# A change to a kernel

A Trainium2 kernel in raw Bass. Each change is traced through the code before it is run; then its result is given, and at the end why.

## The inputs

From the reference program:

~~~python
kernel_name = 'mk_sandwich_d2_jaxref_r8_501cb5'
~~~

The reference program's inputs, by name, type and shape:

~~~text
L0_attn_inputs: float32 [8, 1024, 128]
L0_attn_W_Q: float32 [128, 1024]
L0_attn_W_K: float32 [128, 1024]
L0_attn_W_V: float32 [128, 1024]
L0_attn_W_fc: float32 [1024, 128]
L0_attn_gamma: float32 [128]
L0_attn_beta: float32 [128]
L0_ffn_w1_w: float32 [512, 128]
L0_ffn_w1_s: float32 [512]
L0_ffn_w2_w: float32 [512, 128]
L0_ffn_w2_s: float32 [512]
L0_ffn_h1_w: float32 [512, 512]
L0_ffn_h1_s: float32 [512]
L0_ffn_h2_w: float32 [512, 512]
L0_ffn_h2_s: float32 [512]
L0_ffn_w3_w: float32 [128, 512]
L0_ffn_w3_s: float32 [128]
L1_attn_Wqkv: float32 [384, 128]
L1_attn_bqkv: float32 [384]
L1_attn_Wgate: float32 [128, 128]
L1_attn_bgate: float32 [128]
L1_attn_Wout: float32 [128, 128]
L1_attn_bout: float32 [128]
L1_attn_pos_bias: float32 [68, 16]
L1_attn_offsets: int32 [68]
L1_ffn_w1_w: float32 [512, 128]
L1_ffn_w1_s: float32 [512]
L1_ffn_w2_w: float32 [512, 128]
L1_ffn_w2_s: float32 [512]
L1_ffn_h1_w: float32 [512, 512]
L1_ffn_h1_s: float32 [512]
L1_ffn_h2_w: float32 [512, 512]
L1_ffn_h2_s: float32 [512]
L1_ffn_w3_w: float32 [128, 512]
L1_ffn_w3_s: float32 [128]
~~~

## The kernel

This version passes the check below. Parts that the changes do not touch are left out, as marked.

~~~python
import numpy as np
from contextlib import ExitStack
import concourse.bass as bass
from concourse import mybir
F32 = mybir.dt.float32
F32R = mybir.dt.float32r
I32 = mybir.dt.int32
ALU = mybir.AluOpType
ACT = mybir.ActivationFunctionType
AX = mybir.AxisListType
P = 128
B, N, D = 8, 1024, 128
# ... lines 13 to 30 left out
class Norm:
    def __init__(self, nc, buffers, sem, tag):
# ... lines 33 to 37 left out
        self.rstd_ready = sem(f"{tag}_rstd_ready")
# ... lines 39 to 45 left out
    def root(self, pool, minus_half):
        pool.wait_ge(self.moments_done, NT)
        self.nc.gpsimd.tensor_scalar(self.var_eps[:, :], self.mean_var[:, :, 1], EPS, None,
                                     ALU.add).then_inc(self.eps_added, 1)
        pool.wait_ge(self.eps_added, 1)
        self.nc.gpsimd.tensor_tensor(self.rstd[:, :], self.var_eps[:, :], minus_half,
                                     ALU.pow).then_inc(self.rstd_ready, 1)
    def apply(self, dve, out, src, done, tiles=range(NT)):
        dve.wait_ge(self.moments_done, NT)
        dve.wait_ge(self.rstd_ready, 1)
# ... lines 56 to 91 left out
def linear_attention(nc, x_in, x_out, W_Q, W_K, W_VT, W_fc, gamma, beta, c_ident, c_headcol, c_headsel):
    with ExitStack() as ctx:
# ... lines 94 to 104 left out
        minus_half = sb("minus_half", [P, NT])
# ... lines 106 to 120 left out
        norm_in_bufs = norm_buffers(sb, "norm_in")
        norm_sum_bufs = norm_buffers(sb, "norm_sum")
        norm_out_bufs = norm_buffers(sb, "norm_out")
        def program(sem, others):
            norm_in = Norm(nc, norm_in_bufs, sem, "norm_in")
# ... lines 126 to 131 left out
            constants_ready = sem("constants_ready")
# ... lines 133 to 157 left out
            def head_dve(dve, s):
                dve.wait_ge(x_loaded, 16)
                norm_in.statistics(fresh)
                norm_in.moments(dve)
                norm_in.apply(dve, xn[s], fresh, xn_ready)
# ... lines 163 to 192 left out
            def tail_pool(pool):
                norm_sum.root(pool, minus_half[:, :])
                norm_out.root(pool, minus_half[:, :])
# ... lines 196 to 198 left out
            def set_up():
                with nc.Block() as block:
# ... lines 201 to 213 left out
                    def _(pool):
                        nc.gpsimd.memset(minus_half[:, :], -0.5).then_inc(constants_ready, 1)
                        for i in range(2):
                            nc.gpsimd.memset(xn[i][:, :, D:D + 1], 1.0).then_inc(constants_ready, 1)
                        pool.wait_ge(constants_ready, 3)
                        norm_in.root(pool, minus_half[:, :])
# ... lines 220 to 259 left out
            def turn(k, s, has_head=True, has_tail=True):
                with nc.Block() as block:
# ... lines 262 to 270 left out
                    def _(pool):
                        if has_tail:
                            tail_pool(pool)
                        if has_head:
                            norm_in.root(pool, minus_half[:, :])
# ... lines 276 to 452 left out
def feed_forward(nc, tag, x_in, x_out, w1t, w1s, w2t, w2s, h1t, h1s, h2t, h2s, w3t, w3s, c_ident):
    with ExitStack() as ctx:
# ... lines 455 to 464 left out
        minus_half = sb("minus_half", [P, NT])
# ... lines 466 to 475 left out
        norm_in_bufs = norm_buffers(sb, "norm_in")
        norm_out_bufs = norm_buffers(sb, "norm_out")
        def program(sem, others):
            norm_in = Norm(nc, norm_in_bufs, sem, "norm_in")
# ... lines 480 to 482 left out
            constants_ready = sem("constants_ready")
# ... lines 484 to 537 left out
            def head_step(dve, s, i):
                if i == 0:
                    dve.wait_ge(x_loaded, 16)
                    norm_in.statistics(fresh, first)
                elif i == 1:
                    norm_in.statistics(fresh, second)
                elif i == 2:
                    norm_in.moments(dve)
                elif i == 3:
                    norm_in.apply(dve, xn, fresh, xn_ready, first)
                elif i == 4:
                    norm_in.apply(dve, xn, fresh, xn_ready, second)
# ... lines 550 to 567 left out
            def set_up():
                with nc.Block() as block:
# ... lines 570 to 585 left out
                    def _(pool):
                        nc.gpsimd.memset(minus_half[:, :], -0.5).then_inc(constants_ready, 1)
                        pool.wait_ge(constants_ready, 1)
                        norm_in.root(pool, minus_half[:, :])
# ... lines 590 to 611 left out
            def tail():
                with nc.Block() as block:
# ... lines 614 to 618 left out
                    def _(pool):
                        norm_out.root(pool, minus_half[:, :])
# ... lines 621 to 630 left out
            def turn(k, s, has_head=True, has_tail=True):
                with nc.Block() as block:
# ... lines 633 to 641 left out
                    def _(pool):
                        if has_head:
                            norm_in.root(pool, minus_half[:, :])
                        if has_tail:
                            norm_out.root(pool, minus_half[:, :])
# ... lines 647 to 758 left out
def window_attention(nc, x_in, x_out, WqkvT, bqkv, WgateT, bgate, WoutT, bout, pos_bias, offsets,
                     c_ident, c_dist, c_head_rows, c_turned, table):
    with ExitStack() as ctx:
# ... lines 762 to 773 left out
        minus_half = sb("minus_half", [P, NT])
# ... lines 775 to 808 left out
        norm_in_bufs = norm_buffers(sb, "norm_in")
        norm_out_bufs = norm_buffers(sb, "norm_out")
        def program(sem, others):
            norm_in = Norm(nc, norm_in_bufs, sem, "norm_in")
# ... lines 813 to 823 left out
            constants_ready = sem("constants_ready")
# ... lines 825 to 899 left out
            def head_step(dve, s, i, stored_before):
                pair = range(2 * (i % 6), 2 * (i % 6) + 2)
                if 0 <= i < 4:
                    if i == 0:
                        dve.wait_ge(x_loaded, 16)
                    norm_in.statistics(x[s], pair)
                elif i == 4:
                    norm_in.moments(dve)
                elif 6 <= i < 10:
                    if i == 6 and stored_before:
                        dve.wait_ge(stored, 16)
                    norm_in.apply(dve, xn, x[s], xn_ready, pair)
# ... lines 912 to 937 left out
                    nc.vector.tensor_tensor(
                        flat[:, 4 * c:4 * c + 4, 32 * g:32 * g + 32].rearrange("p t (i e) -> p t i e", i=GH),
                        bank[:, :, :, 0:HD], rden[:, :, :, :].broadcast_to([P, 4, GH, HD]),
                        ALU.mult).then_inc(divided, 1)
            def tail_gate(dve, s):
                divide(dve, NG - 1, 0, last_back_mm, last_rden_ready, last_flat_ready)
                dve.wait_ge(last_flat_ready, NC)
                nc.vector.tensor_tensor(flat[:, :, :], flat[:, :, :], gate[s][:, :, :], ALU.mult).then_inc(gated, 1)
            def tail_flat_t(pe):
                pe.wait_ge(gated, 1)
                for t in range(NT):
                    pe.transpose(ps[:, TR + t // 4, (t % 4) * P:(t % 4 + 1) * P], flat[:, t, :],
                                 ident[:, :]).then_inc(flat_t_mm, 1)
            def tail_act(act):
                for c in range(NC):
                    act.wait_ge(flat_t_mm, 4 * (c + 1))
                    nc.scalar.copy(flat_t[:, c * CH:(c + 1) * CH], ps[:, TR + c, :]).then_inc(flat_t_ready, 1)
            def tail_out(pe):
                for t in range(NT):
                    if t % 4 == 0:
                        pe.wait_ge(flat_t_ready, t // 4 + 1)
                    pe.matmul(ps[:, TR + t // 4, (t % 4) * D:(t % 4 + 1) * D], flat_t[:, t * P:(t + 1) * P],
                              wout[:, :], start=True, stop=True).then_inc(out_mm, 1)
            def tail_z(dve):
                for c in range(NC):
                    dve.wait_ge(out_mm, 4 * (c + 1))
                    nc.vector.tensor_tensor(z[:, 4 * c:4 * c + 4, :],
                                            ps[:, TR + c, :].rearrange("p (t d) -> p t d", t=4),
                                            bout_b[:, None, :].broadcast_to([P, 4, D]), ALU.add).then_inc(z_ready, 1)
            def tail_step(dve, s, i):
                pair = range(2 * (i % 6), 2 * (i % 6) + 2)
                if 0 <= i < 4:
                    if i == 0:
                        dve.wait_ge(z_ready, NC)
                    norm_out.statistics(z, pair)
                elif i == 4:
                    norm_out.moments(dve)
                elif 6 <= i < 10:
                    norm_out.apply(dve, z, z, z_normed, pair)
            def tail_pool(pool, s):
                norm_out.root(pool, minus_half[:, :])
                pool.wait_ge(z_normed, NT)
                nc.gpsimd.tensor_tensor(z[:, :, :], x[s][:, :, :], z[:, :, :], ALU.add).then_inc(y_ready, 1)
            def tail_store(sp, k):
                sp.wait_ge(y_ready, 1)
                sp.dma_start(rows(x_out, k), z[:, :, :]).then_inc(stored, 16)
            def set_up():
                with nc.Block() as block:
                    @block.sync
                    def _(sp):
                        sp.dma_start(x[0][:, :, :], rows(x_in, 0)).then_inc(x_loaded, 16)
                        sp.dma_start(raw[:, 0:3 * D], WqkvT).then_inc(w_in, 16)
                        sp.dma_start(raw[:, 3 * D:], WgateT).then_inc(w_in, 16)
                        sp.dma_start(wout[:, :], WoutT).then_inc(w_in, 16)
                        sp.dma_start(bq[:, :], bqkv[0:D].rearrange("(p a) -> p a", a=1)).then_inc(w_in, 16)
                        sp.dma_start(bk[:, :], bqkv[D:2 * D].rearrange("(p a) -> p a", a=1)).then_inc(w_in, 16)
                        sp.dma_start(bvg_b[:, 0:D], bqkv[2 * D:].rearrange("(a d) -> a d", a=1).broadcast_to([P, D])).then_inc(w_in, 16)
                        sp.dma_start(bvg_b[:, D:], bgate.rearrange("(a d) -> a d", a=1).broadcast_to([P, D])).then_inc(w_in, 16)
                        sp.dma_start(bout_b[:, :], bout.rearrange("(a d) -> a d", a=1).broadcast_to([P, D])).then_inc(w_in, 16)
                        sp.dma_start(pos[:, :], pos_bias).then_inc(w_in, 16)
                        sp.dma_start(off_i[:, :], offsets.rearrange("(p a) -> p a", a=1)).then_inc(w_in, 16)
                        sp.dma_start(dist, c_dist).then_inc(w_in, 16)
                        sp.dma_start(ident[:, :], c_ident).then_inc(w_in, 16)
                        sp.dma_start(head_rows[:, :, :], c_head_rows.rearrange("p (a i) -> p a i", a=2)).then_inc(w_in, 16)
                        sp.dma_start(turned, c_turned).then_inc(w_in, 16)
                        sp.wait_ge(table_step, 4)
                        sp.dma_start(table, bias_row).then_inc(table_out, 16)
                        sp.wait_ge(table_out, 16)
                        heads = 3 * GH
                        for dst, n, h, nh in ((bias_qk[:, :, :], 0, 0, H1),
                                              (prob[:, :].rearrange("p (h n) -> p h n", h=heads), 1, 0, heads),
                                              (last_rows, 1, heads, H1 - heads)):
                            src = bass.AP(table.tensor, (2 * h + n) * TAB + 1, [[1, P], [2 * TAB, nh], [1, WIN]])
                            sp.dma_start(dst, src).then_inc(table_in, 16)
                    @block.gpsimd
                    def _(pool):
                        nc.gpsimd.memset(minus_half[:, :], -0.5).then_inc(constants_ready, 1)
                        nc.gpsimd.memset(ones[:, :], 1.0).then_inc(w_ready, 1)
                        nc.gpsimd.memset(vp[:, :, :, :], 0.0).then_inc(w_ready, 1)
                        pool.wait_ge(w_ready, 2)
# ... lines 1018 to 1026 stand in the diff
                        act.wait_ge(constants_ready, 4)
                        for i in range(GH):
                            nc.scalar.activation(kz[96:128, :, i, :], f32(kz[96:128, :, i, :]), ACT.Identity,
                                                 bias=head_rows[96:128, 1, i:i + 1])
                    @block.vector
                    def _(dve):
                        dve.wait_ge(w_in, 14 * 16)
                        nc.vector.tensor_copy(off_f[:, :], off_i[:, :]).then_inc(hit_ready, 1)
                        dve.wait_ge(hit_ready, 1)
                        nc.vector.tensor_scalar(hit, dist, off_f[:, 0:1], None, ALU.is_equal).then_inc(hit_ready, 1)
                        split(nc, dve, wqk_hi[:, :], wqk_lo[:, :], raw[:, 0:2 * D], hit_ready, 2)
                        split(nc, dve, wvg_hi[:, :], wvg_lo[:, :], raw[:, 2 * D:], hit_ready, 4)
                        nc.vector.tensor_scalar(bq[:, :], bq[:, :], float(HD) ** -0.5, None, ALU.mult)
                        nc.vector.tensor_copy(ident_r[:, :], ident[:, :])
                        for n in range(2):
                            dve.wait_ge(table_mm, n + 1)
                            nc.vector.tensor_scalar(missing[:, n, :], ps[0:H1, 2 + n, 0:TAB], -1.0, FAR, ALU.add,
                                                    ALU.mult).then_inc(table_step, 1)
                            dve.wait_ge(table_step, 2 * n + 1)
                            nc.vector.tensor_tensor(bias_row[:, n, :], ps[0:H1, n, 0:TAB], missing[:, n, :],
                                                    ALU.add).then_inc(table_step, 1)
                        for i in range(10):
                            head_step(dve, 0, i, False)
                        head_lower(dve)
                        for n in range(2 * H1):
                            dve.wait_ge(flip_mm, n + 1)
                            h, rows_ = n % H1, ps[:, n % 4, 0:WIN]
                            if n >= H1:
                                nc.vector.tensor_copy(bias_qk[:, h, :], rows_).then_inc(flip_copied, 2)
                            elif h in vector_heads:
                                nc.vector.tensor_copy(bias_kq[:, vector_heads.index(h), :], rows_).then_inc(flip_copied, 2)
                            else:
                                m = tensor_heads.index(h)
                                split(nc, dve, bias_kq_hi[:, m, :], bias_kq_lo[:, m, :], rows_, flip_copied, 2 * n)
                    @block.tensor
                    def _(pe):
                        pe.wait_ge(w_ready, 1)
                        pe.wait_ge(hit_ready, 2)
                        for n in range(2):
                            cols = slice(n * TAB, (n + 1) * TAB)
                            pe.matmul(ps[0:H1, n, 0:TAB], pos[:, :], hit[:, cols], start=True, stop=True)
                            pe.matmul(ps[0:H1, 2 + n, 0:TAB], ones[:, :], hit[:, cols], start=True, stop=True).then_inc(table_mm, 1)
                        pe.wait_ge(w_in, 14 * 16)
                        head_pe(pe)
                        pe.wait_ge(table_in, 3 * 16)
                        for n in range(2 * H1):
                            h = n % H1
                            if n < H1:
                                src = bias_qk[:, h, :]
                            elif h < 3 * GH:
                                src = prob[:, h * WIN:(h + 1) * WIN]
                            else:
                                src = last_rows[:, h - 3 * GH, :]
                            if n >= 4:
                                pe.wait_ge(flip_copied, 2 * (n - 3))
                            pe.matmul(ps[:, n % 4, 0:WIN], turned, src, start=True, stop=True).then_inc(flip_mm, 1)
            def tail():
                with nc.Block() as block:
                    @block.sync
                    def _(sp):
                        tail_store(sp, B - 1)
                        sp.wait_ge(stored, 16)
                    @block.gpsimd
                    def _(pool):
                        tail_pool(pool, 1)
                    @block.scalar
                    def _(act):
                        tail_act(act)
                    @block.vector
                    def _(dve):
                        tail_gate(dve, 1)
                        tail_z(dve)
                        for i in range(10):
                            tail_step(dve, 1, i)
                    @block.tensor
                    def _(pe):
                        back(pe, last_back_mm)
                        tail_flat_t(pe)
                        tail_out(pe)
            def turn(k, s, has_head=True, has_tail=True):
                with nc.Block() as block:
# ... lines 1108 to 1134 left out
                    def _(pool):
# ... lines 1136 to 1139 left out
                        if has_head:
                            norm_in.root(pool, minus_half[:, :])
# ... lines 1142 to 1427 left out
~~~

## The check

Each version is built for the chip and then run in the instruction-level simulator with its race detector on. The run must end, and the outputs must be finite and agree with the reference within bounds. A version can fail by a data race, a semaphore race, a deadlock, NaN or inf, wrong values, a read of memory that it has not written, or a refusal by the build. The simulator fills memory that was never written with NaN and refuses most reads of bytes that still belong to an earlier tile. The race detector takes semaphore waits and drains, with what follows from them, as order. Queue order serves between TensorE's matmuls and transposes, except in the row-tile case below; on another engine it does not order a compute instruction's write after an earlier compute instruction's read, whatever the distance. It also counts as data races, when nothing orders them, two engines on one PSUM bank and 32-partition quadrant, reads included; two matmuls from different row tiles of one tiling mode into one bank and quadrant; and two Pool instructions in which different Q7 cores both read or both write the same 16 partitions, the cores being counted from each operand's start partition. A wait on an engine's compute instruction covers its earlier compute instructions. Most reads of SBUF or PSUM bytes last written under another tensor's name are refused, padding included.

## Change 1, to the kernel above

~~~diff
--- before.py
+++ after.py
@@ -1018,9 +1018,9 @@
                         nc.gpsimd.memset(vp[:, :, :, HD:HD + 1], 1.0).then_inc(constants_ready, 1)
                         nc.gpsimd.memset(negtop[:, :, :], 0.0).then_inc(constants_ready, 1)
                         pool.wait_ge(constants_ready, 3)
+                        norm_in.root(pool, minus_half[:, :])
+                        pool.wait_ge(norm_in.rstd_ready, 1)
                         nc.gpsimd.memset(f32(kz[96:128, :, :, :]), 0.0).then_inc(constants_ready, 1)
-                        pool.wait_ge(constants_ready, 4)
-                        norm_in.root(pool, minus_half[:, :])
                     @block.scalar
                     def _(act):
                         head_act(act)
~~~

### Trace

1. There is one hunk, in window attention's `set_up`, Pool stream. `norm_in.root(pool, minus_half[:, :])` moves above the memset of `f32(kz[96:128, :, :, :])`. `pool.wait_ge(norm_in.rstd_ready, 1)` is inserted between the two. `pool.wait_ge(constants_ready, 4)` goes. Touched: `kz` partitions 96 to 127, `var_eps`, `rstd`, and the semaphores `constants_ready`, `eps_added`, `rstd_ready`, `moments_done`. No shape, PSUM bank or allocation changes.

2. Does the count of `constants_ready` still work? The increments are `minus_half` 1, `vp[..., HD:HD + 1]` 2, `negtop` 3, `kz` 4. Pool waits for 3 before the root, so all three earlier memsets are complete. The `kz` increment is issued only after that wait, so it cannot help meet 3. ACT's `act.wait_ge(constants_ready, 4)` needs all four, and the fourth is still made. The count holds.

3. Does the root read a finished `minus_half`? Its pow takes `minus_half`, written by the first memset and covered by the wait for 3. `var_eps` is handed from the add to the pow by `pool.wait_ge(eps_added, 1)`. `mean_var` is guarded by `moments_done` at NT. None of these relied on the `kz` memset or on the removed wait for 4.

4. Can the Q7 cores clash? The Trainium skill's GPSIMD page says consecutive Pool instructions are no barrier between the cores. Under the check's counting from the start partition, a memset at 96 gives cores 0 and 1 partitions 96 to 127, whereas a 128-partition operand gives these to cores 6 and 7. The old wait for 4 separated the memset from the root that followed. Now the root comes first: its add is closed by `eps_added`, its pow increments `rstd_ready`, and `pool.wait_ge(norm_in.rstd_ready, 1)` holds the memset until the pow has finished. The earlier memsets are covered by waits on `w_ready` 2 and `constants_ready` 3. No printed Pool instruction follows the `kz` memset in this block, so the removed wait has no successor to protect. The clash is excluded by the inserted wait.

5. Can the new order deadlock? Pool now stalls at `moments_done` before it can raise `constants_ready` to 4. DVE reaches moments after `w_in` at 224, its hit and split work, and two trips of `table_mm`. PE supplies `table_mm` from `w_ready` and `hit_ready`; its w_ready need is met by Pool's early memsets. DVE then runs i = 0 to 3 statistics, i = 4 moments, and i = 6 to 9 apply, which waits for `rstd_ready`. Pool raises that before the `kz` memset. SP's `table_step` 4 comes from DVE before its head steps. In the printed streams only ACT waits for 4, after `head_act(act)`. No printed edge runs from that ACT wait back to moments, so no cycle appears.

6. Is the new wait on `rstd_ready` ambiguous? In this pass it gets one increment, from the pow, and the threshold is 1. DVE's `apply` waits for the same value, so two readers of one monotone count are harmless. How the semaphores are cleared between blocks is left out; the wait finishes inside the Pool body of this block.

7. Is every use of `kz[96:128]` still ordered after the zero fill? Formerly the memset preceded the root, so anything downstream of `rstd_ready` was also after the memset. That implied order is now gone. The printed use, ACT's Identity over `f32(kz[96:128, :, i, :])` for each i in GH, sits behind `act.wait_ge(constants_ready, 4)`, a direct wait on the memset, so it reads zeros and adds `head_rows[96:128, 1, i]`.

8. Could `head_act`, `head_lower` or `head_pe` touch these rows earlier? Their bodies are left out. The printed lines treat the rows as a one-time constant: zero fill, then a per-head bias in `set_up`, with no later printed refresh. If `head_act` wrote data there, the bias pass would add to that data once only. That makes an early access unlikely but does not exclude it.

9. Operand legality is unchanged: the same memset and the same root run on Pool, on SBUF tensors used by those calls before. The riskiest access is the delayed `kz` memset against ACT's Identity, closed by `act.wait_ge(constants_ready, 4)`; the Q7 hazard is closed by the `rstd_ready` wait. The remaining doubt is an unseen early access to rows 96 to 127. The forecast is a pass.

Verdict before the run: it passes the check (chance of passing: 87 in 100).

### Result

The version passed the check.

## Why change 1 passed

A near version failed with a data race:

~~~text
RaceCondition: Serialization hazard (Pool instruction with Q7 core 6 writing SBUF partitions 96-111 then Pool instruction with Q7 core 0 writing SBUF partitions 96-111): the earlier instruction is Pool instruction #112 and engine Pool is only synchronized with Pool instructions through #111 when the current instruction issues; two Q7 cores both reading, or both writing, the same 16 SBUF partitions at the same time can corrupt data and hang the Pool engine (seen on trn2 hardware). Make the Pool engine wait for the earlier instruction's completion before it issues the current one.
Earlier instruction:
[cut]
~~~

From that version to this one:

~~~diff
--- before.py
+++ after.py
@@ -1020,4 +1020,5 @@
                         pool.wait_ge(constants_ready, 3)
                         norm_in.root(pool, minus_half[:, :])
+                        pool.wait_ge(norm_in.rstd_ready, 1)
                         nc.gpsimd.memset(f32(kz[96:128, :, :, :]), 0.0).then_inc(constants_ready, 1)
                     @block.scalar
~~~

The dangerous spot is the seam between the root and the `kz` memset on Pool. The root's pow is a tensor_tensor on 128-partition operands, so the core serving partitions 96-111 is core 6. The memset's operand starts at 96, so core 0 serves the same 16 partitions. The GPSIMD page states that one Pool instruction does not hold the next back until all cores finish; a wait on the completion semaphore does.

Here `pool.wait_ge(norm_in.rstd_ready, 1)` is that wait: the pow itself carries `.then_inc(self.rstd_ready, 1)`, so the memset issues only after it.

The near version differs by that one line. Its message names core 6 writing 96-111, then core 0 writing 96-111, with Pool known complete only through #111 while the earlier instruction is #112. That fits the pow, likely #112, followed by the memset; the ids are not tied to lines in the print, though `eps_added` already covers the add. In the kernel before the change the order was reversed, and `pool.wait_ge(constants_ready, 4)` separated memset from root.

The delay to the memset is harmless at the printed user: ACT still waits for `constants_ready` 4 before the Identity over `kz[96:128, :, i, :]`. That consecutive Pool instructions are no barrier between the cores comes from the skill page; the counting of cores from the start partition comes from the check, and the message fits it.

On a chip. No chip run of this version is shown, and a pass in the simulator leaves that open.

The trace in hindsight. Step 4 decided it: it found the core clash (6 against 0 at 96-111, 7 against 1 at 112-127) and the inserted wait that removes it. Its counts hold: `constants_ready` 3 then 4, `w_in` 14 × 16 = 224, `rstd_ready` 1. Step 5 on deadlock and step 8 on early access to `kz` rest partly on left-out bodies (`head_act`, `head_pe`, `head_lower`), and step 6 on unprinted semaphore clearing; the pass shows that none of these breaks the simulated run.

To carry over. When Pool instructions are reordered and one operand starts at a partition other than the other's, check that a wait that covers the earlier one, or an explicit drain or draining barrier, stands between them at the new seam; a wait that served the old order does not carry over.
